# A change to a kernel

A Trainium2 kernel in raw Bass. Each change is traced through the code before it is run; then its result is given, and at the end why.

## The inputs

From the reference program:

~~~python
kernel_name = 'mk_xattn_ffn_d1_seqx_r2_6e91ce'
~~~

The reference program's inputs, by name, type and shape:

~~~text
x: float32 [8, 512, 1024]
ctx_2048: float32 [8, 512, 1024]
L0_xattn_time_decay: float32 [1024]
L0_xattn_time_first: float32 [1024]
L0_ffn_w_up: float32 [2048, 1024]
L0_ffn_w_down: float32 [1024, 2048]
~~~

## The kernel

This version passes the check below. Parts that the changes do not touch are left out, as marked.

~~~python
from contextlib import ExitStack
import numpy as np
import concourse.bass as bass
from concourse import mybir
F32 = mybir.dt.float32
F32R = mybir.dt.float32r
BF16 = mybir.dt.bfloat16
ALU = mybir.AluOpType
ACT = mybir.ActivationFunctionType
AX_X = mybir.AxisListType.X
P = 128
EPS = 1e-5
QMAX = 127.0
LN_EXP_SET = 6
MAGIC = 1.5 * 2.0**23
def ffn_wkv_program(nc, x, ctx, time_decay, time_first, w_up, w_down, h128, h16i8, h8i16, ident, out):
    B, T, C = x.shape
    F = w_up.shape[0]
    TT = T // P
    CC = C // P
    FC = F // P
    LX = P // CC
    LH = P // FC
    MX = P // LX
    MH = P // LH
    HALF = C // 2
# ... lines 27 to 29 left out
    with es:
        def sb(name, shape, dt=F32):
            return es.enter_context(nc.sbuf_tensor(name, shape, dt))
        def sem(name):
            return es.enter_context(nc.semaphore(name))
        pair = [es.enter_context(nc.psum_tensor(f"pair{i}", [P, 1024], F32)) for i in range(4)]
# ... lines 36 to 47 left out
        front = sb("front", [P, 4096])
# ... lines 49 to 84 left out
        names = (
            "dve_passed pool_passed const_in ch_in negs_ready ch_step w_abs w_abs_act w_tot w_scale w_cmp w_tern w_turn w_out idb_done "
            "kx_in bn_done k_stats k_ln k_nr k_done "
            "kT_done vT_done ek_ready ev_done scan_done nd_done ln_done rec_ready y0_done y_done yrow_done "
            "x2_done x2Tp_done x2T_ready zxp_done zx_ready "
            "up_done relu_ready sq_done hi_ready lo_ready lowh_done zh_ready "
# ... lines 91 to 106 left out
        def w_tile(w, i):
            if w == 0:
                return wdnT_words[:, i * C:(i + 1) * C] if i < 8 else arena[:, 16384 + (i - 8) * C:16384 + (i - 7) * C]
            return arena[:, 16384 + F * (i % 4):16384 + F * (i % 4) + F]
        def abs_slot(i):
            return arena[:, 8192 + F * (i % 2):8192 + F * (i % 2) + F]
        def tern_tile(w, i):
            if w == 0:
                return hbuf[:, 512 * (i % 2):512 * (i % 2) + 512].bitcast(BF16)
            return arena[:, 8192 + 1024 * (i % 2):8192 + 1024 * (i % 2) + 1024].bitcast(BF16)
        def cmp_tile(w, i):
            if w == 0:
                return hbuf[:, 1024 + 512 * (i % 2):1024 + 512 * (i % 2) + 512].bitcast(BF16)
            return arena[:, 10240 + 1024 * (i % 2):10240 + 1024 * (i % 2) + 1024].bitcast(BF16)
        UPS = [range(0, 3), range(3, 5), range(5, 8), range(8, 10), range(10, 12), range(12, 14), range(14, 16),
               range(0)]
        LOWS = [range(0)] + UPS[:-1]
        def nth(chunks, k):
            return chunks[k:k + 1]
        def iterations(eng, body):
            body(-1, True, False)
            with eng.Fori(0, B - 1) as b:
                body(b, True, True)
            body(B - 1, False, True)
        @block.sync
        def _(sp):
# ... lines 133 to 139 left out
            for i in range(0, FC, 2):
                both = (wdnT_words[:, i * C:(i + 2) * C] if i < 8
                        else arena[:, 16384 + (i - 8) * C:16384 + (i - 6) * C])
                sp.dma_start(both.rearrange("p (n c) -> p n c", n=2),
                             up_rows[i:i + 2].rearrange("n p c -> p n c")).then_inc(w_in[i // 2], 16)
            def load_rows(n):
                sp.dma_start(kb, hbm["x"][n]).then_inc(s["kx_in"], 16)
            def load_v(n, c):
                sp.dma_start(vr[:, c % 2], hbm["ctx"][n][:, :, c * P:(c + 1) * P]).then_inc(v_in[c % 2], 16)
            def load_x2(n, t):
                sp.dma_start(x2row[:, t, :], hbm["x"][n][:, t, :]).then_inc(x2_in[t], 16)
            def deal_x(f, c):
                sp.wait_ge(s["zx_ready"], CC * f + c + 1)
                sp.dma_start(dealt_x[c * LX:(c + 1) * LX],
                             zx[:, c % 2, :]).then_inc(dealx[c % 2], 16)
            def deal_h(b, j):
                sp.wait_ge(s["zh_ready"], FC * b + j + 1)
                sp.dma_start(dealt_h[j * LH:(j + 1) * LH],
                             zh[j % 2]).then_inc(dealh[j % 2], 16)
            def load_down_again(i):
                sp.dma_start(w_tile(1, i), down_rows[i]).then_inc(wd2_in[i % 4], 16)
# ... lines 161 to 172 left out
            def body(b, has_front, has_back):
                f = b + 1
                if has_front:
                    sp.wait_ge(s["vT_done"], CC * f + 1)
                    load_v(f, 2)
                for c in range(CC):
                    for j in nth(LOWS[c], 0) if has_back else ():
                        deal_h(b, j)
                    if has_front and c + 3 < CC:
                        sp.wait_ge(s["vT_done"], CC * f + c + 2)
                        load_v(f, c + 3)
                    for j in LOWS[c][1:] if has_back else ():
                        deal_h(b, j)
                    if has_front and c >= 2:
                        deal_x(f, c - 2)
                    if not has_back and c + 4 < CC:
                        sp.wait_ge(s["w_tern"], FC + c + 1)
                        load_down_again(c + 4)
                if has_front:
                    sp.wait_ge(s["kT_done"], CC * f + CC)
                    nxt = (b + 2) % B
                    load_rows(nxt)
                    sp.wait_ge(s["vT_done"], CC * f + CC)
                    load_v(nxt, 0)
                    load_v(nxt, 1)
                if has_front:
                    deal_x(f, CC - 2)
                    deal_x(f, CC - 1)
                if not has_back:
                    sp.wait_ge(s["w_turn"], 2 * FC)
                for t in range(TT):
                    if has_back:
                        sp.wait_ge(s["out_done"], 2 * TT * b + 2 * t + 2)
                        sp.dma_start(hbm["out"][b][:, t, :], resid[:, t, :]).then_inc(s["stored"], 16)
                    if has_front:
                        if has_back:
                            sp.wait_ge(s["stored"], 16 * (TT * b + t + 1))
                        sp.dma_start(resid[:, t, :], x2row[:, t, :]).then_inc(copied[t], 16)
                    if has_front and not has_back:
                        sp.wait_ge(copied[t], 16)
                        load_x2(nxt, t)
                    elif has_front:
                        sp.wait_ge(copied[t], 16 * f + 16)
                        load_x2(nxt, t)
# ... lines 217 to 224 left out
        def _(pe):
            ones = x2T[:, 0, 0:P]
            def total_abs(w):
                if w == 0:
                    pe.wait_ge(s["w_abs"], 1 + FC // 2)
                pe.wait_ge(s["w_abs_act"], (FC // 2, FC // 2 + CC)[w])
                pe.matmul(bank[w][:, 0:16], ones, wsum[:, w, :], start=True, stop=True).then_inc(s["w_tot"], 1)
            def turn_w(w, i):
                pe.wait_ge(s["w_tern"], FC * w + i + 1)
                groups = (MX, MH)[w] // 8
                for g in range(groups):
                    total = FC * w + i * groups + g
                    if w == 1 and total == FC:
                        pe.wait_ge(s["w_scale"], 8)
                    if total >= 2:
                        pe.wait_ge(s["w_out"], total - 1)
                    elif total == 0:
                        pe.wait_ge(s["w_scale"], 1)
                    dst = bank[(0, 1)[total % 2] if w == 1 else 2 + total % 2][:, :].bitcast(BF16)
                    view = tern_tile(w, i).rearrange("p (h l m) -> p m h l", h=(CC, FC)[w], m=(MX, MH)[w])
                    for m in range(8):
                        mm = pe.transpose(dst[:, m * P:(m + 1) * P], view[:, 8 * g + m], idb[:, :])
                    mm.then_inc(s["w_turn"], 1)
            def turn_k(f, c):
                if c == 0:
                    pe.wait_ge(s["k_done"], TT * f + TT)
                if c >= 2:
                    pe.wait_ge(s["ek_ready"], CC * f + c)
                for t in range(TT):
                    mm = pe.transpose(bank[2 if c == 0 else 4][:, t * P:(t + 1) * P], kb[:, t, c * P:(c + 1) * P],
                                      idf[:, :])
                mm.then_inc(s["kT_done"], 1)
            def turn_v(f, c):
                pe.wait_ge(v_in[c % 2], 16 * (CC // 2 * f + c // 2 + 1))
                if c >= 2:
                    pe.wait_ge(s["ev_done"], CC * f + c)
                for t in range(TT):
                    mm = pe.transpose(bank[3 if c == 0 else 5][:, t * P:(t + 1) * P], vr[:, c % 2, t, :], idf[:, :])
                mm.then_inc(s["vT_done"], 1)
            def turn_y(f, c):
                pe.wait_ge(s["y_done"], CC * f + c + 1)
                if 2 <= c < CC - 1:
                    pe.wait_ge(s["zx_ready"], CC * f + c - 1)
                elif c == CC - 1:
                    pe.wait_ge(s["zx_ready"], CC * f + c - 1)
                for t in range(TT):
                    mm = pe.transpose(bank[6][:, t * P:(t + 1) * P], yT[:, t * P:(t + 1) * P], idf[:, :])
                mm.then_inc(s["yrow_done"], 1)
            def turn_x2(f, c):
                pe.wait_ge(s["x2_done"], CC * f + c + 1)
                if c >= 1:
                    pe.wait_ge(s["x2T_ready"], CC * f + c)
                for t in range(TT):
                    mm = pe.transpose(bank[7][:, t * P:(t + 1) * P], x2row[:, t, c * P:(c + 1) * P], idf[:, :])
                mm.then_inc(s["x2Tp_done"], 1)
            def low_x(f, c):
                where = 6 if c < CC - 2 else 4 + (c - (CC - 2))
                pe.wait_ge(s["x2T_ready"], CC * f + c + 1)
                pe.matmul(bank[where][:, :], H128[:, :], x2T[:, c % 2, :], start=True, stop=True)\
                    .then_inc(s["zxp_done"], 1)
            def up(b, j, has_front):
                if j == 0:
                    pe.wait_ge(s["qxT_ready"], TT * b + TT)
                if j >= 2:
                    pe.wait_ge(s["relu_ready"], FC * b + j - 1)
                if j == 1 and has_front:
                    pe.wait_ge(s["ev_done"], CC * (b + 1) + 1)
                elif j == 1:
                    pe.wait_ge(s["out_done"], 2 * TT * b)
                for m in range(MX):
                    mm = pe.matmul(bank[(j + 1) % 2][:, :], wupT[:, m, j * P:(j + 1) * P], qxT[:, m, :],
                                   start=(m == 0), stop=(m == MX - 1))
                mm.then_inc(s["up_done"], 1)
            def low_h(b, j):
                pe.wait_ge(s["lo_ready"], FC * b + j + 1)
                if j >= 2:
                    pe.wait_ge(s["zh_ready"], FC * b + j - 1)
                pe.matmul(bank[2 + j % 2][:, :], H128r[:, :], sqhi[:, j % 3, :], start=True, stop=False)
                pe.matmul(bank[2 + j % 2][:, :], H128r[:, :], sqlo[:, j % 2, :], start=False, stop=True)\
                    .then_inc(s["lowh_done"], 1)
            def high_h(b, t, halves=(0, 1)):
                if t == 0 and halves[0] == 0:
                    for i in range(2):
                        pe.wait_ge(dealh[i], 8 * FC * b + 8 * FC)
                for g in halves:
                    if t >= 1:
                        pe.wait_ge(s["q2_ready"], 2 * TT * b + 2 * (t - 1) + g + 1)
                    for m in range(MH // 2):
                        mm = pe.matmul(pair[g][:, m * P:(m + 1) * P],
                                       dealt_h[:, MH // 2 * g + m, t * P:(t + 1) * P], H16I8[:, :],
                                       start=True, stop=True)
                    mm.then_inc(s["g2_done"], 1)
            def high_x(f, t):
                if t == 0:
                    for i in range(2):
                        pe.wait_ge(dealx[i], 8 * CC * f + 8 * CC)
                else:
                    pe.wait_ge(s["qx_ready"], TT * f + t)
                for m in range(MX):
                    mm = pe.matmul(bank67[:, m * P:(m + 1) * P], dealt_x[:, m, t * P:(t + 1) * P],
                                   H8I16[:, :], start=True, stop=True)
                mm.then_inc(s["gx_done"], 1)
            def turn_qx(f, b, t, has_back):
                pe.wait_ge(s["qx_plain"], TT * f + t + 1)
                if has_back:
                    pe.wait_ge(s["q2T_ready"], 2 * TT * b + 2 * min(t + 2, TT))
                if t >= 1:
                    pe.wait_ge(s["qxT_ready"], TT * f + t)
                for m in range(MX):
                    mm = pe.transpose(turned[:, m * P:(m + 1) * P], qx[:, m * P:(m + 1) * P], idb[:, :])
                mm.then_inc(s["qxTp_done"], 1)
            def turn_q2(b, f, t, g, has_front):
                pe.wait_ge(s["q2_plain"], 2 * TT * b + 2 * t + g + 1)
                if g >= 1 or t >= 1:
                    pe.wait_ge(s["q2T_ready"], 2 * TT * b + 2 * t + g)
                if g == 0 and t >= 2 and has_front:
                    pe.wait_ge(s["qxT_ready"], TT * f + t - 1)
                for m in range(MH // 2):
                    mm = pe.transpose(turned[:, m * P:(m + 1) * P], q2[:, g, m * P:(m + 1) * P], idb[:, :])
                mm.then_inc(s["q2Tp_done"], 1)
            def down(b, t, h, m0, m1):
                where = 0 if t == TT - 1 and h == 1 else 4
                if m0 == 0:
                    if h == 0:
                        pe.wait_ge(s["q2T_ready"], 2 * TT * b + 2 * t + 2)
                    if (t >= 1 or h >= 1) and where == 4:
                        pe.wait_ge(s["out_done"], 2 * TT * b + 2 * t + h)
                for m in range(m0, m1):
                    mm = pe.matmul(bank[where][:, :], q2T[:, t % 2, m, :], wdnT[:, m, h * HALF:(h + 1) * HALF],
                                   start=(m == 0), stop=(m == MH - 1), skip_group_check=True)
                if m1 == MH:
                    mm.then_inc(s["down_done"], 1)
            total_abs(0)
            pe.wait_ge(s["idb_done"], 2)
            for i in range(FC):
                turn_w(0, i)
            total_abs(1)
            pe.wait_ge(s["w_out"], FC)
            def body(b, has_front, has_back):
                f = b + 1
                if has_front:
                    turn_k(f, 0)
                    turn_v(f, 0)
                for c in range(CC):
                    ups, lows = (UPS[c], LOWS[c]) if has_back else (range(0), range(0))
                    for j in nth(ups, 0):
                        up(b, j, has_front)
                    if has_front and c + 1 < CC:
                        turn_k(f, c + 1)
                    for j in nth(lows, 0):
                        low_h(b, j)
                    if has_front and c + 1 < CC:
                        turn_v(f, c + 1)
                    if has_front and c >= 1:
                        turn_y(f, c - 1)
                    for j in nth(ups, 1):
                        up(b, j, has_front)
                    for j in nth(lows, 1):
                        low_h(b, j)
                    if has_front and c >= 1:
                        turn_x2(f, c - 1)
                    for j in nth(ups, 2):
                        up(b, j, has_front)
                    for j in nth(lows, 2):
                        low_h(b, j)
                    if has_front and c >= 2:
                        low_x(f, c - 2)
                    if not has_back:
                        turn_w(1, c)
                if has_front:
                    turn_y(f, CC - 1)
                if has_back:
                    high_h(b, 0)
                if has_front:
                    turn_x2(f, CC - 1)
                    low_x(f, CC - 2)
                    low_x(f, CC - 1)
                if has_back:
                    high_h(b, 1, (0,))
                    turn_q2(b, f, 0, 0, has_front)
                    high_h(b, 1, (1,))
                    turn_q2(b, f, 0, 1, has_front)
                for t in range(1, TT + 1):
                    if has_back and 2 <= t < TT:
                        high_h(b, t)
                    if has_front and t == TT:
                        high_x(f, t - 1)
                    if has_back and t >= 1:
                        down(b, t - 1, 0, 0, MH)
                    if has_front and t >= 2:
                        turn_qx(f, b, t - 2, has_back)
                    if has_front and t < TT:
                        high_x(f, t - 1)
                    if has_back and t < TT:
                        turn_q2(b, f, t, 0, has_front)
                    if has_back and t >= 1:
                        down(b, t - 1, 1, 0, MH // 2)
                    if has_back and t < TT:
                        turn_q2(b, f, t, 1, has_front)
                    if has_back and t < TT:
                        down(b, t - 1, 1, MH // 2, MH)
                if has_back:
                    down(b, TT - 1, 1, MH // 2, 3 * MH // 4)
                if has_front:
                    turn_qx(f, b, TT - 1, has_back)
                if has_back:
                    down(b, TT - 1, 1, 3 * MH // 4, MH)
            iterations(pe, body)
        @block.scalar
        def _(act):
            act.add_instruction(mybir.InstLoadActFuncSet(name=nc.get_next_instruction_name(),
                                                         engine=mybir.EngineType.Activation,
                                                         act_func_set_id=LN_EXP_SET))
            act.wait_ge(s["ch_in"], 32)
            act.activation(decay, tdu[:, 0, :], ACT.Exp).then_inc(s["ch_step"], 1)
            act.wait_ge(s["ch_step"], 1)
            act.activation(decay, decay, ACT.Exp, scale=-1.0).then_inc(s["ch_step"], 1)
# ... lines 442 to 449 left out
            def w_out(w, i):
                groups = (MX, MH)[w] // 8
                for g in range(groups):
                    total = FC * w + i * groups + g
                    act.wait_ge(s["w_turn"], total + 1)
                    src = bank[(0, 1)[total % 2] if w == 1 else 2 + total % 2][:, :].bitcast(BF16)
                    dst = (wupT, wdnT)[w][:, 8 * g:8 * g + 8, i * P:(i + 1) * P]
                    act.activation(dst, src.rearrange("p (m l) -> p m l", m=8), ACT.Copy).then_inc(s["w_out"], 1)
            def ln_rows(n):
                act.wait_ge(s["k_stats"], n + 1)
                act.activation(lnv, vpe, ACT.Ln).then_inc(s["k_ln"], 1)
                act.wait_ge(s["k_ln"], 2 * n + 1)
                act.activation(r0, lnv, ACT.Exp, scale=-0.5).then_inc(s["k_ln"], 1)
            def exp_k(f, c):
                act.wait_ge(s["kT_done"], CC * f + c + 1)
                if c >= 2:
                    act.wait_ge(s["nd_done"], CC * f + c - 1)
                act.activation(e[:, c % 2, 1, :], bank[2 if c == 0 else 4][:, :], ACT.Exp,
                               bias=negs[:, c:c + 1]).then_inc(s["ek_ready"], 1)
            def recip(f, c):
                act.wait_ge(s["nd_done"], CC * f + c + 1)
                if c >= 1:
                    act.wait_ge(s["y0_done"], CC * f + c)
                act.activation(rec, nd[:, 1, :], ACT.Ln, scale=esneg[:, c:c + 1]).then_inc(s["ln_done"], 1)
                act.wait_ge(s["ln_done"], CC * f + c + 1)
                act.activation(rec, rec, ACT.Exp, scale=-1.0, bias=negs[:, c:c + 1]).then_inc(s["rec_ready"], 1)
            def x2T_out(f, c):
                act.wait_ge(s["x2Tp_done"], CC * f + c + 1)
                if c >= 2:
                    act.wait_ge(s["zxp_done"], CC * f + c - 1)
                act.activation(x2T[:, c % 2, :], bank[7][:, :], ACT.Copy).then_inc(s["x2T_ready"], 1)
            def zx_out(f, c):
                act.wait_ge(s["zxp_done"], CC * f + c + 1)
                if c >= 2:
                    act.wait_ge(dealx[c % 2], 8 * CC * f + 16 * (c // 2))
                where = 6 if c < CC - 2 else 4 + (c - (CC - 2))
                act.activation(zx[:, c % 2, :], bank[where][:, :], ACT.Copy).then_inc(s["zx_ready"], 1)
            def relu(b, j):
                act.wait_ge(s["up_done"], FC * b + j + 1)
                if j >= 2:
                    act.wait_ge(s["lo_ready"], FC * b + j - 1)
                act.activation(hr[:, j % 2, :], bank[(j + 1) % 2][:, :], ACT.Relu).then_inc(s["relu_ready"], 1)
                if j >= 3:
                    act.wait_ge(s["lowh_done"], FC * b + j - 2)
                act.wait_ge(s["relu_ready"], FC * b + j + 1)
                act.activation(sqhi[:, j % 3, :], hr[:, j % 2, :], ACT.Square).then_inc(s["hi_ready"], 1)
            def zh_out(b, j):
                act.wait_ge(s["lowh_done"], FC * b + j + 1)
                if j >= 2:
                    act.wait_ge(dealh[j % 2], 8 * FC * b + 16 * (j // 2))
                act.activation(zh[j % 2], bank[2 + j % 2][:, :], ACT.Copy).then_inc(s["zh_ready"], 1)
            def quant_h(b, t):
                act.wait_ge(s["s2_ready"], TT * b + t + 1)
                for g in range(2):
                    act.activation(q2m[:, g, :], pair[g][:, :], ACT.Copy, scale=s2[:, t:t + 1], bias=MAGIC)\
                        .then_inc(s["q2_ready"], 1)
            def q2T_out(b, t, g):
                act.wait_ge(s["q2Tp_done"], 2 * TT * b + 2 * t + g + 1)
                if t >= 2 and g == 0:
                    act.wait_ge(s["down_done"], 2 * TT * b + 2 * (t - 1))
                act.activation(q2T[:, t % 2, 8 * g:8 * g + 8, :],
                               turned.rearrange("p (m t) -> p m t", m=8), ACT.Copy)\
                    .then_inc(s["q2T_ready"], 1)
            def sumsq_x(f, t):
                if t == 0:
                    for i in range(2):
                        act.wait_ge(dealx[i], 8 * CC * f + 8 * CC)
                act.wait_ge(s["stepx"], 3 * (TT * f + t) + 1)
                act.activation(junk.rearrange("p a t -> p (a t)")[:, 1:C], bank67[:, 1:C], ACT.Square,
                               accum_out=sqx[:, t:t + 1]).then_inc(s["sumsq_done"], 1)
                act.wait_ge(s["sumsq_done"], TT * f + t + 1)
                act.activation(lnx[:, t:t + 1], sqx[:, t:t + 1], ACT.Ln, scale=1.0 / C**2, bias=EPS)\
                    .then_inc(s["lnx_done"], 1)
                act.wait_ge(s["lnx_done"], TT * f + t + 1)
                act.activation(stdx[:, t:t + 1], lnx[:, t:t + 1], ACT.Exp, scale=0.5).then_inc(s["std_ready"], 1)
            def quant_x(f, t):
                act.wait_ge(s["sx_ready"], TT * f + t + 1)
                act.activation(qxm[:, 0:1], bank67[:, 0:1], ACT.Copy, scale=0.0, bias=MAGIC)
                act.activation(qxm[:, 1:C], bank67[:, 1:C], ACT.Copy, scale=sx[:, t:t + 1], bias=MAGIC)\
                    .then_inc(s["qx_ready"], 1)
            for i in range(FC):
                w_out(0, i)
                if i % 2 == 1:
                    j = i // 2
                    act.wait_ge(wd_in[j % 2], 16 * (j // 2 + 1))
                    act.wait_ge(s["w_abs_act"], FC // 2 if j < 4 else FC // 2 + j - 3)
                    act.activation(front[:, (j % 4) * 1024:(j % 4) * 1024 + 1024].bitcast(BF16), abs_slot(j),
                                   ACT.Abs, accum_out=wsum[:, 1, j:j + 1]).then_inc(s["w_abs_act"], 1)
                if i == FC - 4:
                    ln_rows(0)
            act.wait_ge(s["w_abs_act"], FC // 2 + CC)
            act.wait_ge(s["ch_step"], 4)
            def body(b, has_front, has_back):
                f = b + 1
                if has_front:
                    exp_k(f, 0)
                for c in range(CC):
                    ups, lows = (UPS[c], LOWS[c]) if has_back else (range(0), range(0))
                    for j in nth(ups, 0):
                        relu(b, j)
                    if has_front and c + 1 < CC:
                        exp_k(f, c + 1)
                    for j in nth(lows, 0):
                        zh_out(b, j)
                    if has_front and c >= 1:
                        recip(f, c)
                    for j in nth(ups, 1):
                        relu(b, j)
                    if has_front and c == 0:
                        recip(f, c)
                    for j in nth(lows, 1):
                        zh_out(b, j)
                    if has_front and c >= 1:
                        x2T_out(f, c - 1)
                    for j in nth(ups, 2):
                        relu(b, j)
                    for j in nth(lows, 2):
                        zh_out(b, j)
                    if has_front and c >= 2:
                        zx_out(f, c - 2)
                    if not has_back:
                        w_out(1, c)
                if has_front:
                    x2T_out(f, CC - 1)
                    zx_out(f, CC - 2)
                    zx_out(f, CC - 1)
                for t in range(TT + 1):
                    if has_back and t < TT:
                        quant_h(b, t)
                    if has_back and t < TT:
                        q2T_out(b, t, 0)
                    if has_front and t >= 1:
                        sumsq_x(f, t - 1)
                    if has_front and t >= 1:
                        quant_x(f, t - 1)
                    if has_back and t < TT:
                        q2T_out(b, t, 1)
                    if has_front and t == 3:
                        ln_rows(b + 2)
                if has_front:
                    act.activation(rx, lnx, ACT.Exp, scale=-0.5).then_inc(s["rx_ready"], 1)
            iterations(act, body)
        @block.vector
        def _(dve):
            dve.memset(x2T[:, 0, 0:P], 1.0).then_inc(s["w_abs"], 1)
            dve.memset(wsum[:, 1, CC:16], 0.0)
            dve.wait_ge(s["const_in"], 64)
            dve.tensor_copy(idb[:, :], idf[:, :]).then_inc(s["idb_done"], 1)
            dve.tensor_copy(H128r[:, :], H128[:, :]).then_inc(s["idb_done"], 1)
            dve.wait_ge(s["ch_in"], 32)
            dve.tensor_scalar(upr, tdu[:, 1, :], 87.0, None, ALU.min).then_inc(s["k_nr"], 1)
            dve.wait_ge(s["k_nr"], 1)
            dve.tensor_scalar(negs, upr, 0.0, -0.5, ALU.max, ALU.mult).then_inc(s["negs_ready"], 1)
            for i in range(0, FC, 2):
                dve.wait_ge(w_in[i // 2], 16)
                dve.tensor_reduce(wsum[:, 0, i:i + 1], w_tile(0, i), AX_X, ALU.add,
                                  apply_absolute_value=True).then_inc(s["w_abs"], 1)
            def w_scales(w):
                dve.wait_ge(s["w_tot"], w + 1)
                scale, half, nhalf, per = (wsc[:, w, k:k + 1] for k in range(4))
                k = 4 * w
                dve.tensor_reduce(scale, bank[w][:, 0:16], AX_X, ALU.add).then_inc(s["w_scale"], 1)
                dve.wait_ge(s["w_scale"], k + 1)
                dve.tensor_scalar(scale, scale, 1.0 / (C * F), EPS, ALU.mult, ALU.max).then_inc(s["w_scale"], 1)
                dve.wait_ge(s["w_scale"], k + 2)
                dve.tensor_scalar(half, scale, 0.5, None, ALU.mult)
                dve.tensor_scalar(nhalf, scale, -0.5, None, ALU.mult).then_inc(s["w_scale"], 1)
                dve.tensor_scalar(per, scale, 1.0 / (QMAX * (32.0, 1.0)[w]), None, ALU.mult)\
                    .then_inc(s["w_scale"], 1)
                dve.wait_ge(s["w_scale"], k + 4)
            def ternary(w, i):
                half, nhalf = wsc[:, w, 1:2], wsc[:, w, 2:3]
                if i >= 2:
                    dve.wait_ge(s["w_turn"], FC * w + (i - 1) * (1, 2)[w])
                if w == 0:
                    dve.tensor_scalar(cmp_tile(0, i), w_tile(0, i), nhalf, None, ALU.is_lt).then_inc(s["w_cmp"], 1)
                dve.wait_ge(s["w_cmp"], FC * w + i + 1)
                dve.scalar_tensor_tensor(out=tern_tile(w, i), in0=w_tile(w, i), scalar=half, in1=cmp_tile(w, i),
                                         op0=ALU.is_gt, op1=ALU.subtract).then_inc(s["w_tern"], 1)
            wdn_per = wsc[:, 1, 3:4]
            wup_per = wsc[:, 0, 3:4]
            def row_stats(n, lo, hi):
                if lo == 0:
                    dve.wait_ge(s["kx_in"], 16 * n + 16)
                for t in range(lo, hi):
                    for h in range(2):
                        dve.bn_stats(stats[:, t, h, :], kb[:, t, h * 512:(h + 1) * 512]).then_inc(s["bn_done"], 1)
                dve.wait_ge(s["bn_done"], 3 * TT * n + 3 * lo + 2 * (hi - lo))
                dve.sem_inc(s["dve_passed"], 1)
                for t in range(lo, hi):
                    dve.bn_aggr(mv[:, t, :], stats[:, t, :, :].rearrange("p h s -> p (h s)")).then_inc(s["bn_done"], 1)
            def row_var(n):
                dve.wait_ge(s["bn_done"], 3 * TT * n + 3 * TT)
                dve.tensor_scalar(vpe, mv[:, :, 1], EPS, None, ALU.add).then_inc(s["k_stats"], 1)
            def newton(r, v, tmp, dst, chain, base):
                dve.tensor_tensor(tmp, r, r, ALU.mult).then_inc(chain, 1)
                dve.wait_ge(chain, base + 1)
                dve.tensor_tensor(tmp, tmp, v, ALU.mult).then_inc(chain, 1)
                dve.wait_ge(chain, base + 2)
                dve.tensor_scalar(tmp, tmp, -0.5, 1.5, ALU.mult, ALU.add).then_inc(chain, 1)
                dve.wait_ge(chain, base + 3)
                dve.tensor_tensor(dst, r, tmp, ALU.mult).then_inc(chain, 1)
                dve.wait_ge(chain, base + 4)
            def row_scale(n):
                dve.wait_ge(s["k_ln"], 2 * n + 2)
                newton(r0, vpe, nra, rstd, s["k_nr"], 5 * n + 1)
                dve.scalar_tensor_tensor(out=nmr, in0=mv[:, :, 0], scalar=-1.0, in1=rstd, op0=ALU.mult,
                                         op1=ALU.mult).then_inc(s["k_nr"], 1)
            def add_y(f, c, has_back):
                if c == 0:
                    for t in range(TT):
                        dve.wait_ge(x2_in[t], 16 * f + 16)
                dve.wait_ge(s["yrow_done"], CC * f + c + 1)
                dve.tensor_tensor(x2row[:, :, c * P:(c + 1) * P], x2row[:, :, c * P:(c + 1) * P],
                                  bank[6][:, :].rearrange("p (t c) -> p t c", t=TT), ALU.subtract)\
                    .then_inc(s["x2_done"], 1)
            def wkv(f, c, has_back):
                d = decay[:, c:c + 1].to_broadcast([P, T])
                slot = e[:, c % 2]
                dve.wait_ge(s["ek_ready"], CC * f + c + 1)
                dve.wait_ge(s["vT_done"], CC * f + c + 1)
                dve.tensor_tensor(slot[:, 0, :], slot[:, 1, :], bank[3 if c == 0 else 5][:, :], ALU.mult)\
                    .then_inc(s["ev_done"], 1)
                dve.tensor_tensor_scan(st[:, 1, 1:T + 1], d, slot[:, 1, :], 0.0, ALU.mult, ALU.add)\
                    .then_inc(s["scan_done"], 1)
                dve.wait_ge(s["ev_done"], CC * f + c + 1)
                dve.tensor_tensor_scan(st[:, 0, 1:T + 1], d, slot[:, 0, :], 0.0, ALU.mult, ALU.add)\
                    .then_inc(s["scan_done"], 1)
                dve.tensor_copy(st[:, :, 0:1], slot[:, :, 0:1]).then_inc(s["scan_done"], 1)
                dve.wait_ge(s["scan_done"], 3 * (CC * f + c + 1))
                dve.scalar_tensor_tensor(out=nd, in0=slot, scalar=gain[:, c:c + 1], in1=st[:, :, 0:T],
                                         op0=ALU.mult, op1=ALU.add).then_inc(s["nd_done"], 1)
                if c >= 1:
                    add_y(f, c - 1, has_back)
                if not has_back:
                    ternary(1, c)
                dve.wait_ge(s["rec_ready"], CC * f + c + 1)
                dve.tensor_tensor(nd, nd, rec.unsqueeze(1).to_broadcast([P, 2, T]), ALU.mult)\
                    .then_inc(s["y0_done"], 1)
                dve.wait_ge(s["y0_done"], CC * f + c + 1)
                if c >= 1:
                    dve.wait_ge(s["yrow_done"], CC * f + c)
                dve.scalar_tensor_tensor(out=yT, in0=nd[:, 1, :], scalar=2.0, in1=nd[:, 0, :],
                                         op0=ALU.subtract, op1=ALU.mult).then_inc(s["y_done"], 1)
            def scale_h(b, t):
                for g in range(2):
                    dve.wait_ge(s["g2_done"], 2 * TT * b + 2 * t + g + 1)
                    dve.tensor_reduce(a2p[:, g:g + 1], pair[g][:, :], AX_X, ALU.max, apply_absolute_value=True)\
                        .then_inc(s["amax2"], 1)
                col = slice(t, t + 1)
                n = 3 * (TT * b + t)
                dve.wait_ge(s["amax2"], 2 * TT * b + 2 * t + 2)
                dve.tensor_reduce(amx2[:, col], a2p[:, :], AX_X, ALU.max).then_inc(s["step2"], 1)
                dve.wait_ge(s["step2"], n + 1)
                dve.tensor_tensor(m2[:, col], amx2[:, col], e2[:, col], ALU.max).then_inc(s["step2"], 1)
                dve.wait_ge(s["step2"], n + 2)
                dve.reciprocal(inv2[:, col], m2[:, col]).then_inc(s["step2"], 1)
                dve.wait_ge(s["step2"], n + 3)
                dve.tensor_scalar(s2[:, col], inv2[:, col], QMAX, None, ALU.mult).then_inc(s["s2_ready"], 1)
                dve.scalar_tensor_tensor(out=gam[:, col], in0=m2[:, col], scalar=wdn_per, in1=beta[:, col],
                                         op0=ALU.mult, op1=ALU.mult).then_inc(s["gam_ready"], 1)
            def plain_q2(b, t, g):
                dve.wait_ge(s["q2_ready"], 2 * TT * b + 2 * t + g + 1)
                if t >= 1:
                    dve.wait_ge(s["q2Tp_done"], 2 * TT * b + 2 * t + g - 1)
                dve.tensor_scalar(q2[:, g, :], q2m[:, g, :], -MAGIC, None, ALU.add).then_inc(s["q2_plain"], 1)
            def amax_x(f, t):
                col = slice(t, t + 1)
                dve.wait_ge(s["gx_done"], TT * f + t + 1)
                dve.tensor_reduce(axm[:, col], bank67[:, 1:C], AX_X, ALU.max, apply_absolute_value=True)\
                    .then_inc(s["stepx"], 1)
            def scale_x(f, t):
                col = slice(t, t + 1)
                n = 3 * (TT * f + t)
                dve.wait_ge(s["std_ready"], TT * f + t + 1)
                dve.wait_ge(s["stepx"], n + 1)
                dve.tensor_scalar(mxx[:, col], stdx[:, col], EPS * C**0.5, axm[:, col], ALU.mult, ALU.max)\
                    .then_inc(s["stepx"], 1)
                dve.wait_ge(s["stepx"], n + 2)
                dve.reciprocal(invx[:, col], mxx[:, col]).then_inc(s["stepx"], 1)
                dve.wait_ge(s["stepx"], n + 3)
                dve.tensor_scalar(sx[:, col], invx[:, col], QMAX, None, ALU.mult).then_inc(s["sx_ready"], 1)
            def qxT_out(f, t):
                dve.wait_ge(s["qxTp_done"], TT * f + t + 1)
                dve.tensor_copy(qxT[:, :, t * P:(t + 1) * P], turned.rearrange("p (m t) -> p m t", m=MX))\
                    .then_inc(s["qxT_ready"], 1)
            def plain_qx(f, t):
                dve.wait_ge(s["qx_ready"], TT * f + t + 1)
                if t >= 1:
                    dve.wait_ge(s["qxTp_done"], TT * f + t)
                dve.tensor_scalar(qx, qxm, -MAGIC, None, ALU.add).then_inc(s["qx_plain"], 1)
            def residual(b, t, h):
                if t == 0 and h == 0:
                    for i in range(TT):
                        dve.wait_ge(copied[i], 16 * b + 16)
                if h == 0:
                    dve.wait_ge(s["gam_ready"], TT * b + t + 1)
                dve.wait_ge(s["down_done"], 2 * TT * b + 2 * t + h + 1)
                half = resid[:, t, h * HALF:(h + 1) * HALF]
                where = 0 if t == TT - 1 and h == 1 else 4
                dve.scalar_tensor_tensor(out=half, in0=bank[where][:, :], scalar=gam[:, t:t + 1], in1=half,
                                         op0=ALU.mult, op1=ALU.add).then_inc(s["out_done"], 1)
            def token_scales(f):
                dve.wait_ge(s["rx_ready"], f + 1)
                n = 10 * f
                ch = s["beta_step"]
                dve.tensor_scalar(vx, sqx, 1.0 / C**2, EPS, ALU.mult, ALU.add).then_inc(ch, 1)
                dve.wait_ge(ch, n + 1)
                newton(rx, vx, nrx, vx, ch, n + 1)
                dve.scalar_tensor_tensor(out=alpha, in0=mxx, scalar=wup_per, in1=vx, op0=ALU.mult,
                                         op1=ALU.mult).then_inc(ch, 1)
                dve.wait_ge(ch, n + 6)
                dve.tensor_tensor(beta, alpha, alpha, ALU.mult).then_inc(ch, 1)
                dve.wait_ge(ch, n + 7)
                dve.tensor_scalar(beta, beta, F**-0.5, None, ALU.mult).then_inc(ch, 1)
                dve.wait_ge(ch, n + 8)
                dve.reciprocal(e2, beta).then_inc(ch, 1)
                dve.wait_ge(ch, n + 9)
                dve.tensor_scalar(e2, e2, EPS, None, ALU.mult).then_inc(ch, 1)
                dve.wait_ge(ch, n + 10)
            w_scales(0)
            for i in range(FC):
                if i == FC // 2:
                    row_stats(0, 0, TT)
                    row_var(0)
                if i == FC - 2:
                    row_scale(0)
                ternary(0, i)
            w_scales(1)
            dve.wait_ge(s["ch_step"], 4)
            def body(b, has_front, has_back):
                f = b + 1
                if has_front:
                    for c in range(CC):
                        wkv(f, c, has_back)
                        if has_back and c == 1:
                            token_scales(b)
                    add_y(f, CC - 1, has_back)
                else:
                    token_scales(b)
                for t in range(TT + 1):
                    if has_back and t < TT:
                        scale_h(b, t)
                    if has_back and t < TT:
                        plain_q2(b, t, 0)
                        plain_q2(b, t, 1)
                    if has_front and t == TT:
                        amax_x(f, t - 1)
                    if has_back and t >= 1:
                        residual(b, t - 1, 0)
                    if has_front and t >= 2:
                        qxT_out(f, t - 2)
                    if has_front and 1 <= t < TT:
                        amax_x(f, t - 1)
                    if has_front and t >= 1:
                        scale_x(f, t - 1)
                    if has_front and t == 1:
                        row_stats(b + 2, 0, 2)
                    if has_front and t == 2:
                        row_stats(b + 2, 2, 4)
                        row_var(b + 2)
                    if has_front and t == 3:
                        row_scale(b + 2)
                    if has_back and 1 <= t < TT:
                        residual(b, t - 1, 1)
                    if has_front and t >= 1:
                        plain_qx(f, t - 1)
                if has_front:
                    qxT_out(f, TT - 1)
                if has_back:
                    residual(b, TT - 1, 1)
            iterations(dve, body)
        @block.gpsimd
        def _(pool):
            def normalise(n):
                pool.wait_ge(s["k_nr"], 5 * n + 6)
                pool.sem_inc(s["pool_passed"], 1)
                for t in range(TT):
                    pool.tensor_scalar(kb[:, t, :], kb[:, t, :], rstd[:, t:t + 1], nmr[:, t:t + 1],
                                       ALU.mult, ALU.add).then_inc(s["k_done"], 1)
            def compare(i):
                if i == 0:
                    pool.wait_ge(s["w_scale"], 8)
                pool.wait_ge(wd2_in[i % 4], 16 * (i // 4 + 1))
                if i >= 2:
                    pool.wait_ge(s["w_tern"], FC + i - 1)
                pool.tensor_scalar(cmp_tile(1, i), w_tile(1, i), wsc[:, 1, 2:3], None, ALU.is_lt)\
                    .then_inc(s["w_cmp"], 1)
            normalise(0)
            def body(b, has_front, has_back):
                if has_back:
                    for j in range(FC):
                        pool.wait_ge(s["hi_ready"], FC * b + j + 1)
                        pool.tensor_tensor(hr[:, j % 2, :], hr[:, j % 2, :], hr[:, j % 2, :], ALU.mult)\
                            .then_inc(s["sq_done"], 1)
                        pool.wait_ge(s["sq_done"], FC * b + j + 1)
                        if j >= 2:
                            pool.wait_ge(s["lowh_done"], FC * b + j - 1)
                        pool.tensor_tensor(sqlo[:, j % 2, :], hr[:, j % 2, :], sqhi[:, j % 3, :].bitcast(F32),
                                           ALU.subtract).then_inc(s["lo_ready"], 1)
                if not has_back:
                    for c in range(CC):
                        compare(c)
                if has_front:
                    normalise(b + 2)
            iterations(pool, body)
_INS = ["x", "ctx_2048", "L0_xattn_time_decay", "L0_xattn_time_first", "L0_ffn_w_up", "L0_ffn_w_down"]
def _hadamard(n):
    h = np.ones((1, 1), np.float32)
    while h.shape[0] < n:
        h = np.block([[h, h], [h, -h]])
    return h
def kernel(**inputs):
# ... lines 863 to 872 left out
    args = [nc.dram_tensor(n + "_dram", a.shape, _mybir.dt.from_np(a.dtype), kind="ExternalInput").ap()
            for n, a in arrays.items()]
    shape = arrays["x"].shape
    args.append(nc.dram_tensor("out_dram", shape, _mybir.dt.float32, kind="ExternalOutput").ap())
# ... lines 877 to 880 left out
~~~

## The check

Each version is built for the chip and then run in the instruction-level simulator with its race detector on. The run must end, and the outputs must be finite and agree with the reference within bounds. A version can fail by a data race, a semaphore race, a deadlock, NaN or inf, wrong values, a read of memory that it has not written, or a refusal by the build. The simulator fills memory that was never written with NaN and refuses most reads of bytes that still belong to an earlier tile.

## Change 1, to the kernel above

~~~diff
--- before.py
+++ after.py
@@ -278,7 +278,7 @@
                     mm = pe.transpose(bank[7][:, t * P:(t + 1) * P], x2row[:, t, c * P:(c + 1) * P], idf[:, :])
                 mm.then_inc(s["x2Tp_done"], 1)
             def low_x(f, c):
-                where = 6 if c < CC - 2 else 4 + (c - (CC - 2))
+                where = {CC - 2: 4, CC - 1: 7}.get(c, 6)
                 pe.wait_ge(s["x2T_ready"], CC * f + c + 1)
                 pe.matmul(bank[where][:, :], H128[:, :], x2T[:, c % 2, :], start=True, stop=True)\
                     .then_inc(s["zxp_done"], 1)
@@ -288,7 +288,7 @@
                 if j >= 2:
                     pe.wait_ge(s["relu_ready"], FC * b + j - 1)
                 if j == 1 and has_front:
-                    pe.wait_ge(s["ev_done"], CC * (b + 1) + 1)
+                    pe.wait_ge(s["nd_done"], CC * (b + 1) + 1)
                 elif j == 1:
                     pe.wait_ge(s["out_done"], 2 * TT * b)
                 for m in range(MX):
@@ -360,11 +360,10 @@
                 turn_w(0, i)
             total_abs(1)
             pe.wait_ge(s["w_out"], FC)
+            turn_k(0, 0)
+            turn_v(0, 0)
             def body(b, has_front, has_back):
                 f = b + 1
-                if has_front:
-                    turn_k(f, 0)
-                    turn_v(f, 0)
                 for c in range(CC):
                     ups, lows = (UPS[c], LOWS[c]) if has_back else (range(0), range(0))
                     for j in nth(ups, 0):
@@ -408,6 +407,8 @@
                     if has_back and 2 <= t < TT:
                         high_h(b, t)
                     if has_front and t == TT:
+                        turn_k(f + 1, 0)
+                        turn_v(f + 1, 0)
                         high_x(f, t - 1)
                     if has_back and t >= 1:
                         down(b, t - 1, 0, 0, MH)
@@ -482,7 +483,7 @@
                 act.wait_ge(s["zxp_done"], CC * f + c + 1)
                 if c >= 2:
                     act.wait_ge(dealx[c % 2], 8 * CC * f + 16 * (c // 2))
-                where = 6 if c < CC - 2 else 4 + (c - (CC - 2))
+                where = {CC - 2: 4, CC - 1: 7}.get(c, 6)
                 act.activation(zx[:, c % 2, :], bank[where][:, :], ACT.Copy).then_inc(s["zx_ready"], 1)
             def relu(b, j):
                 act.wait_ge(s["up_done"], FC * b + j + 1)
@@ -539,10 +540,9 @@
                     ln_rows(0)
             act.wait_ge(s["w_abs_act"], FC // 2 + CC)
             act.wait_ge(s["ch_step"], 4)
+            exp_k(0, 0)
             def body(b, has_front, has_back):
                 f = b + 1
-                if has_front:
-                    exp_k(f, 0)
                 for c in range(CC):
                     ups, lows = (UPS[c], LOWS[c]) if has_back else (range(0), range(0))
                     for j in nth(ups, 0):
@@ -572,19 +572,24 @@
                 if has_front:
                     x2T_out(f, CC - 1)
                     zx_out(f, CC - 2)
+                if has_front and not has_back:
                     zx_out(f, CC - 1)
                 for t in range(TT + 1):
                     if has_back and t < TT:
                         quant_h(b, t)
+                    if has_front and has_back and t == 0:
+                        zx_out(f, CC - 1)
                     if has_back and t < TT:
                         q2T_out(b, t, 0)
+                    if has_front and t == TT:
+                        exp_k(f + 1, 0)
                     if has_front and t >= 1:
                         sumsq_x(f, t - 1)
                     if has_front and t >= 1:
                         quant_x(f, t - 1)
                     if has_back and t < TT:
                         q2T_out(b, t, 1)
-                    if has_front and t == 3:
+                    if has_front and t == 2:
                         ln_rows(b + 2)
                 if has_front:
                     act.activation(rx, lnx, ACT.Exp, scale=-0.5).then_inc(s["rx_ready"], 1)
@@ -663,26 +668,29 @@
                 dve.tensor_tensor(x2row[:, :, c * P:(c + 1) * P], x2row[:, :, c * P:(c + 1) * P],
                                   bank[6][:, :].rearrange("p (t c) -> p t c", t=TT), ALU.subtract)\
                     .then_inc(s["x2_done"], 1)
-            def wkv(f, c, has_back):
+            def scans(f, c):
                 d = decay[:, c:c + 1].to_broadcast([P, T])
                 slot = e[:, c % 2]
                 dve.wait_ge(s["ek_ready"], CC * f + c + 1)
                 dve.wait_ge(s["vT_done"], CC * f + c + 1)
                 dve.tensor_tensor(slot[:, 0, :], slot[:, 1, :], bank[3 if c == 0 else 5][:, :], ALU.mult)\
                     .then_inc(s["ev_done"], 1)
+                if c >= 1:
+                    dve.wait_ge(s["nd_done"], CC * f + c)
                 dve.tensor_tensor_scan(st[:, 1, 1:T + 1], d, slot[:, 1, :], 0.0, ALU.mult, ALU.add)\
                     .then_inc(s["scan_done"], 1)
                 dve.wait_ge(s["ev_done"], CC * f + c + 1)
                 dve.tensor_tensor_scan(st[:, 0, 1:T + 1], d, slot[:, 0, :], 0.0, ALU.mult, ALU.add)\
                     .then_inc(s["scan_done"], 1)
                 dve.tensor_copy(st[:, :, 0:1], slot[:, :, 0:1]).then_inc(s["scan_done"], 1)
+            def num_den(f, c):
+                slot = e[:, c % 2]
                 dve.wait_ge(s["scan_done"], 3 * (CC * f + c + 1))
+                if c >= 1:
+                    dve.wait_ge(s["y_done"], CC * f + c)
                 dve.scalar_tensor_tensor(out=nd, in0=slot, scalar=gain[:, c:c + 1], in1=st[:, :, 0:T],
                                          op0=ALU.mult, op1=ALU.add).then_inc(s["nd_done"], 1)
-                if c >= 1:
-                    add_y(f, c - 1, has_back)
-                if not has_back:
-                    ternary(1, c)
+            def divide(f, c):
                 dve.wait_ge(s["rec_ready"], CC * f + c + 1)
                 dve.tensor_tensor(nd, nd, rec.unsqueeze(1).to_broadcast([P, 2, T]), ALU.mult)\
                     .then_inc(s["y0_done"], 1)
@@ -777,11 +785,19 @@
                 ternary(0, i)
             w_scales(1)
             dve.wait_ge(s["ch_step"], 4)
+            scans(0, 0)
             def body(b, has_front, has_back):
                 f = b + 1
                 if has_front:
                     for c in range(CC):
-                        wkv(f, c, has_back)
+                        num_den(f, c)
+                        if c + 1 < CC:
+                            scans(f, c + 1)
+                        if c >= 1:
+                            add_y(f, c - 1, has_back)
+                        if not has_back:
+                            ternary(1, c)
+                        divide(f, c)
                         if has_back and c == 1:
                             token_scales(b)
                     add_y(f, CC - 1, has_back)
@@ -790,6 +806,8 @@
                 for t in range(TT + 1):
                     if has_back and t < TT:
                         scale_h(b, t)
+                    if has_front and t in (1, 2):
+                        row_stats(b + 2, 2 * t - 2, 2 * t - 1)
                     if has_back and t < TT:
                         plain_q2(b, t, 0)
                         plain_q2(b, t, 1)
@@ -801,12 +819,11 @@
                         qxT_out(f, t - 2)
                     if has_front and 1 <= t < TT:
                         amax_x(f, t - 1)
+                    if has_front and t in (1, 2):
+                        row_stats(b + 2, 2 * t - 1, 2 * t)
                     if has_front and t >= 1:
                         scale_x(f, t - 1)
-                    if has_front and t == 1:
-                        row_stats(b + 2, 0, 2)
                     if has_front and t == 2:
-                        row_stats(b + 2, 2, 4)
                         row_var(b + 2)
                     if has_front and t == 3:
                         row_scale(b + 2)
@@ -815,6 +832,7 @@
                     if has_front and t >= 1:
                         plain_qx(f, t - 1)
                 if has_front:
+                    scans(f + 1, 0)
                     qxT_out(f, TT - 1)
                 if has_back:
                     residual(b, TT - 1, 1)
~~~

### Trace

1. Hunks in order.
 - `low_x`/`zx_out`: chunk CC-1 moves from bank 5 to bank 7; CC-2 stays in bank 4.
 - `up`: the j==1 wait changes from `ev_done` to `nd_done`.
 - PE: `turn_k`/`turn_v` chunk 0 (banks 2, 3) move before the loop and to t==TT for f+1.
 - ACT: `exp_k(0,0)` is hoisted and `exp_k(f+1,0)` put at t==TT; `zx_out(f,CC-1)` goes after `quant_h(b,0)`; `ln_rows` moves from t==3 to t==2.
 - DVE: `wkv` is split into `scans`, `num_den` and `divide`; scans run one chunk ahead (e, st, nd, bank 5/3).
 - DVE: `row_stats` is split in four; `scans(f+1,0)` sits before the last `qxT_out`.

2. Sizes: the code's halves of 512 give C=1024, CC=8. UPS covers 16 chunks, so FC=16, MX=8, MH=16. One T-wide fp32 result fills a bank, T=512, TT=4. `pair[1]` must be banks 2 and 3 for the passing schedule's waits to make sense; the definitions of `bank`, `turned`, `bank67`, `junk`, `e`, `st` are left out.

3. Bank 7 for the last low_x. `turn_x2(f,7)` writes bank 7 and `x2T_out(f,7)` reads it. `low_x(f,7)` waits `x2T_ready >= 8f+8`, so that read is over. `zx_out(f,7)` reads the same bank. The next writer is `high_x(f,0)`, which waits both `dealx` at 64f+64, four deals of 16 each, and deal 7 follows `zx_ready >= 8f+8`. Ordered.

4. Does the delayed `zx_out(f,7)` close a cycle? ACT runs `quant_h(b,0)`, which waits s2 from `scale_h(b,0)`, which needs `high_h(b,0)`. PE issues that before `turn_x2(f,7)`. DVE reaches `scale_h` after `add_y(f,7)`, needing `turn_y(f,7)`, also earlier on PE. PE issues `low_x(f,7)` before `high_h(b,1,(0,))`. Nothing there waits for deal 7; `high_x(f,0)` does, and comes later. No cycle.

5. Bank 2 at t==TT: could `turn_k(f+1,0)` overwrite the last `high_h` result? At t=3 PE has run `turn_q2(b,f,3,1)`, which waits `q2_plain >= 8b+8`; that follows `q2_ready`, incremented by ACT's read of `pair[1]`. `scale_h` read it before. Banks 2 and 3 are free. For b=-1, their earlier readers are `exp_k(0,0)` and `scans(0,0)`, covered by `turn_k(0,2)` and `turn_v(0,2)` waits of 2.

6. Next body: `low_h(b,0)` writes bank 2 and `low_h(b,1)` bank 3. The former waits `lo_ready`, through Pool and `hi_ready` from ACT's `relu(b,0)`, queued after `exp_k(f,0)`; the Trainium skill's PSUM page calls the ScalarE and VectorE queues strict FIFO. For bank 3, `up(b,1)` precedes and waits `nd_done >= 8(b+1)+1`, which follows `scans(f,0)`.

7. Why the up wait matters: `up(b,1)` writes bank 0, where `residual(b-1,3,1)` read. DVE now runs `scans(f,0)` ahead of that residual, so `ev_done` would be too early. `num_den(f,0)` comes after it, so `nd_done` 8f+1 covers it. For b=B-1 the other branch waits `out_done >= 8(B-1)`, and the last of those increments also follows `scans(B,0)`.

8. Banks 4 and 5 at the turn of the loop. `turn_k(f,1)` and `turn_v(f,1)` have no early-slot wait. PE has before them `up(b,0)` with `qxT_ready >= 4b+4`; on DVE that copy follows `residual(.,3,0)`. If `turned` is bank 5, its last reader is that copy itself. Ordered.

9. Chunk 0 inputs. `turn_k(f+1,0)` waits `k_done >= 4(f+1)+4`: `normalise(b+2)` with b+2=f+1. It needs `row_scale` on DVE at t=3, which needs `ln_rows` on ACT at the end of t=2, which needs `row_var` on DVE at t=2. Before `row_var`, DVE needs `down(b,1,0)`, `turn_qx(f,b,0)`, `high_x(f,1)`, all PE t=2 work, and `std_ready` from ACT `sumsq_x(f,1)`, earlier in ACT's t=2. No loop. `turn_v(f+1,0)` waits `v_in[0] >= 16*(4(f+1)+1)`, from `load_v(nxt,0)`. At f=B-1 nxt is 0 and data are loaded again, so spare work still completes.

10. `row_stats` counts: calls (0,1), (1,2), (2,3), (3,4). Waits are 2, 5, 8, 11 above 12n; increments reach 2 then 3, 5 then 6, 8 then 9, 11 then 12. `row_var` waits 12. Exact. `dve_passed` gains increments but no printed wait uses it.

11. Scans ahead: `scans(f,c+1)` overwrites st. It waits `nd_done >= 8f+c+1`, reached by `num_den(f,c)`, its reader. For c=0 of the next item, `ek_ready >= 8(f+1)+1` follows ACT's `recip(f,7)`, which waited `nd_done` 8f+8. The e slot: `exp_k(f,c)` waits `nd_done >= 8f+c-1`, so `num_den(f,c-2)` is done; `scans` writes the slot only after `ek_ready`. `num_den(f,c)` overwrites nd after `y_done >= 8f+c`; for c=0, `add_y(f-1,7)` waited on `yrow_done`, which follows y.

12. Deadlock in the chunk loop, c=3: DVE runs num_den(3), then scans(4), needing `turn_k(4)`, `exp_k(4)`, `turn_v(4)`. PE issues those before `turn_y(2)`. `turn_v(4)` needs `ev_done` 8f+4, scans(3), run last trip. `exp_k(4)` needs `nd_done` 8f+3. ACT puts it before `recip(3)`. In b=-1, `turn_w(1,2)` before them needs `ternary(1,2)`, done. At c=0, `turn_k(1)`/`turn_v(1)` precede `up(b,1)`, whose `nd_done` comes from num_den(0). At c=7 there is no scan. Closed.

13. At t==TT, ACT takes `exp_k(f+1,0)` before `sumsq_x(f,3)`, and PE puts chunk 0 before `high_x(f,3)`; orders agree. DVE's `scans(f+1,0)` follows `plain_qx(f,3)`, so `exp_k` is long issued. `load_rows(nxt)` waits kT at 8f+8, unaffected.

14. Does tail scratch share bytes with the now-live e slot 0? `sumsq_x(f,3)` writes `junk` after `exp_k(f+1,0)`; were junk on e slot 0, values would be wrong. The definitions are left out, so this stays undecided. If junk is nd, `num_den(f+1,0)` follows `plain_qx(f,3)`, which waited on `qx_ready`, after sumsq.

15. Forecast: no printed line shows a fault. The riskiest new access is `turn_k(f+1,0)` into bank 2, closed by `pe.wait_ge(s["q2_plain"], ...)` in `turn_q2`; the remaining doubt is the hidden aliasing of scratch. The version should pass.

Verdict before the run: it passes the check (chance of passing: 73 in 100).

### Result

The version passed the check.

## Why change 1 passed

A near version failed with a data race:

~~~text
RaceCondition: Single-core race (core 0)
WRITE(front) without proper synchronization with prior op READ(front) which is DVE instruction #86, but this WRITE is only synchronized with DVE instructions through #85.
Prior Instruction I-3490 : DVE TensorScalarPtr wait:S[y0_done]>=1 out=[dt.float32@front_set+3584:[[4096, 128], [1, 512]]] in=[dt.float32@front_set+2560:[[4096, 128], [1, 512]], 2, dt.float32@front_set+2048:[[4096, 128], [1, 512]]] op0=AluOpType.subtract reverse0=False op1=AluOpType.mult reverse1=False apply_transpose=False is_tensor_scalar_addr=False is_scalar_tensor_tensor=True is_tensor_tensor_scan=False negate_second_output=False  update:S[y_done]++1
[cut]
~~~

From that version to this one:

~~~diff
--- before.py
+++ after.py
@@ -279,5 +279,5 @@
                 mm.then_inc(s["x2Tp_done"], 1)
             def low_x(f, c):
-                where = 6 if c < CC - 2 else 4 + (c - (CC - 2))
+                where = {CC - 2: 4, CC - 1: 7}.get(c, 6)
                 pe.wait_ge(s["x2T_ready"], CC * f + c + 1)
                 pe.matmul(bank[where][:, :], H128[:, :], x2T[:, c % 2, :], start=True, stop=True)\
@@ -484,5 +484,5 @@
                 if c >= 2:
                     act.wait_ge(dealx[c % 2], 8 * CC * f + 16 * (c // 2))
-                where = 6 if c < CC - 2 else 4 + (c - (CC - 2))
+                where = {CC - 2: 4, CC - 1: 7}.get(c, 6)
                 act.activation(zx[:, c % 2, :], bank[where][:, :], ACT.Copy).then_inc(s["zx_ready"], 1)
             def relu(b, j):
@@ -687,4 +687,6 @@
                 slot = e[:, c % 2]
                 dve.wait_ge(s["scan_done"], 3 * (CC * f + c + 1))
+                if c >= 1:
+                    dve.wait_ge(s["y_done"], CC * f + c)
                 dve.scalar_tensor_tensor(out=nd, in0=slot, scalar=gain[:, c:c + 1], in1=st[:, :, 0:T],
                                          op0=ALU.mult, op1=ALU.add).then_inc(s["nd_done"], 1)
~~~

The rule comes from the code and the message: reissuing `nd` needs the previous chunk's last reader done.

In the passing kernel, `wkv` issued chunk c's `scans` after chunk c-1's `yT` instruction. The wait `dve.wait_ge(s["scan_done"], 3 * (CC * f + c + 1))` before the write of `nd` therefore also covered that reader. Now `scans(f, c + 1)` is issued before `divide(f, c)`, so the same `scan_done` wait is met by instructions older than the reader. The added `dve.wait_ge(s["y_done"], CC * f + c)` restores the order.

The near version lacks that wait. It also still puts the last `low_x` in bank 5, but that bank is PSUM, while the message names `front`, which `sb` allocates in SBUF. The prior read is printed: it waits on `S[y0_done]>=1`, reads `front_set+2560` and `+2048`, and updates `y_done`, so it is the `yT` instruction of `divide(0, 0)`. The write is cut; the only wait that differs stands before `num_den`'s write of `nd`, which points to `num_den(0, 1)`, synchronised only through #85. For c=0, `add_y(f, CC - 1, has_back)` of the previous item waited on `yrow_done`, which follows `y_done`, so no added wait is needed.

Both instructions are then on VectorE, whose queue the Trainium skill calls strict FIFO; it measures stale same-engine reads after writes but does not say whether this write after a read is unsafe. The chip was not run.

The trace in hindsight. The forecast was right. Step 11 decided it, with "`num_den(f,c)` overwrites nd after `y_done >= 8f+c`" and the separate c=0 chain. Step 15 named `turn_k(f+1,0)` as the riskiest access, while the near run shows the `nd` overwrite was the fragile place. Step 2's bank split of `pair[1]` and step 8's case for `turned` rest on left-out definitions. Step 14's doubt about `junk` and e slot 0 also does: the pass shows no conflict in the simulator, and says nothing of the chip.

To carry over. When a producer stage is issued one step ahead, recheck each later wait on that producer: it may have been covering an older reader of a shared buffer, as `scan_done` did for `nd`.
